# Two-stage graph network: sorted edge aggregation, MLP, normalisation and node updates

A Trainium2 kernel in raw Bass, and a series of changes to it. Each change is traced through the code, then its result is given.

The kernel works through 98 blocks of 512 sorted edges, once for the source side and once for the destination side. For each block the tensor, scalar and vector engines make one record per edge, and the scalar engine stores the records to `recs`. The sync engine loads windows of 250 record rows back, the vector engine compares their keys with `node_of` to build one-hots, and the expanded rows in `p_e` are added to `din` into `dout`, which is stored two blocks at a time to `T` or `out`. A flag `fast`, computed from the group starts and from whether `dst` is in order, chooses, after the source side, between this path and a looped fallback that also redoes the source side's sums in `T`. Hand-placed semaphores order all engines and DMAs, and the buffers turn in rings of two to eight slots.

## The inputs

The reference program's inputs, by name, type and shape:

~~~text
x: float32 [100000, 64]
src: int32 [50000]
dst: int32 [50000]
edge_attr_32: float32 [50000, 32]
L0_gnn_u: float32 [16, 1]
L0_gnn_W1: float32 [97, 128]
L0_gnn_b1: float32 [128]
L0_gnn_W2: float32 [128, 64]
L0_gnn_b2: float32 [64]
L1_gnn_W: float32 [64, 64]
L1_gnn_b: float32 [64]
~~~

## The kernel

This version passes the check below. Parts that the changes do not touch are left out, as marked.

~~~python
from contextlib import ExitStack
import concourse.bass as bass
from concourse import mybir
F32 = mybir.dt.float32
I32 = mybir.dt.int32
U32 = mybir.dt.uint32
BF16 = mybir.dt.bfloat16
F16 = mybir.dt.float16
ALU = mybir.AluOpType
ACT = mybir.ActivationFunctionType
AX = mybir.AxisListType
P = 128
N = 100000
E = 50000
FE = 32
D = 64
HID = 128
EPS = 1e-5
COLS = 512
POS = P * COLS
BT = 4
BLK = BT * P
BLOCKS = -(-E // BLK)
PAIRS = BLOCKS // 2
STEP = 1024
GROUP = 256
Q = STEP // GROUP
WP = 125
WROWS = 2 * WP
AHEAD = 2
REC = 98
KEY = 96
GROUPS = 400
SPAN = 7
PAD = GROUPS * GROUP
LAST = BLOCKS * Q
DUMMY = 2 * BLK
ROWS = N + DUMMY
SPARE = ROWS - BLOCKS * STEP
HALF_E = E // 2
LOW = 15
SPLIT = 507 * P
LOW_TOP = SPLIT + 255
HIGH_ADD = 2 ** 16 + 256 - SPLIT
BIG = 3.4028e38
XRING = 8
RRING = 3
WRING = 4
SRC_REC, SRC_WIN, SRC_HOT, SRC_EXP, SRC_ADD, SRC_PUT = 2, 5, 7, 8, 9, 10
DST_REC, DST_WIN, DST_HOT, DST_EXP, DST_ADD, DST_PUT = 3, 6, 8, 9, 10, 11
assert SPARE % 96 == 0 and BLOCKS % 2 == 0 and N <= BLOCKS * STEP <= ROWS and LAST < GROUPS
assert HALF_E < 2 ** LOW and LOW_TOP < 255 * 256 and PAD + HIGH_ADD < 2 ** 17
assert BT * REC <= SPARE // 96 * D
def valid(n):
    return 0 <= n < BLOCKS
def build(nc, x, src, dst, edge_attr, u, W1, b1, W2, b2, W, b, out):
    T = nc.dram_tensor("node_table", [ROWS, D], F32).ap()
    line = nc.dram_tensor("node_line", [2, POS + 2], F32).ap()
    rows_src = nc.dram_tensor("rows_src", [3, POS], F32).ap()
    rows_dst = nc.dram_tensor("rows_dst", [1, POS], F32).ap()
    recs = [nc.dram_tensor(f"records{s}", [(BLOCKS + 1) * BLK, REC], F32).ap() for s in range(2)]
    with ExitStack() as ctx:
        def sb(name, shape, dt=F32):
            return ctx.enter_context(nc.sbuf_tensor(name, shape, dt))
        def ps(name, shape):
            return ctx.enter_context(nc.psum_tensor(name, shape, F32))
        def sem(name):
            return ctx.enter_context(nc.semaphore(name))
        def several(name, k):
            return [sem(f"{name}_{b_}") for b_ in range(k)]
        def two(name):
            return several(name, 2)
        ident = sb("ident", [P, P])
# ... lines 74 to 82 left out
        flip = sb("flip", [P, 7, P])
        psign_i = sb("psign_i", [P, 1], I32)
        psign = sb("psign", [P, 1])
        eps_t = sb("eps_t", [P, 1])
        guard = sb("guard", [1, 2])
        node_i16 = sb("node_i16", [P, GROUP], I32)
        node_of = sb("node_of", [P, GROUP], F16)
        base_i = sb("base_i", [P, GROUPS], I32)
        base_f = sb("base_f", [P, GROUPS])
        span_f = sb("span_f", [P, SPAN])
        limit_i = sb("limit_i", [P, GROUPS], I32)
        limit = sb("limit", [P, GROUPS])
        pad_rec = sb("pad_rec", [P, SPARE // 96 * D])
# ... lines 96 to 157 left out
        feats = [sb(f"feats{b_}", [96, BLK]) for b_ in range(2)]
        carry = sb("carry", [96, 1])
        hid = [sb(f"hid{b_}", [P, BLK]) for b_ in range(2)]
        rec = [sb(f"rec{b_}", [P, BT, REC]) for b_ in range(RRING)]
        win = [sb(f"win{b_}", [P, Q, 2, REC]) for b_ in range(WRING)]
        rest = [sb(f"rest{b_}", [P, BT, D]) for b_ in range(2)]
        rel = [sb(f"rel{b_}", [P, Q, 2]) for b_ in range(2)]
        oneh = [[sb(f"oneh{s}_{b_}", [P, Q, 2, GROUP], BF16) for b_ in range(2)] for s in range(2)]
        din = [sb(f"din{b_}", [P, 2, BLK]) for b_ in range(2)]
        dout = [sb(f"dout{b_}", [P, 2, BLK]) for b_ in range(2)]
        stat = [sb(f"stat{b_}", [P, BT, 6]) for b_ in range(2)]
        mv = [sb(f"mv{b_}", [P, BT, 2]) for b_ in range(2)]
        sd = [sb(f"sd{b_}", [P, BT]) for b_ in range(2)]
        rstd = [sb(f"rstd{b_}", [P, BT]) for b_ in range(2)]
        nmr = [sb(f"nmr{b_}", [P, BT]) for b_ in range(2)]
        hn = [sb(f"hn{b_}", [P, BT, D]) for b_ in range(2)]
# ... lines 174 to 212 left out
        s_idx = sem("indices_ready")
        s_wts = sem("weights_ready")
        pool_blocks = sem("pool_blocks")
        pe_blocks = sem("pe_blocks")
        sp_steps = sem("sp_steps")
        s_r0 = sem("r0_ready")
        s_preset = sem("windows_preset")
        s_start = sem("src_starts_ready")
        gathered = several("gathered", XRING)
        rows_in = two("rows_in")
        scaled, turned, scanned, feats_ok = sem("scaled"), sem("turned"), sem("scanned"), sem("feats_ok")
        z_ok, hid_ok, m_ok = sem("z_ok"), sem("hid_ok"), sem("m_ok")
        upper_ok, rest_ok, middle_ok, lower_ok = sem("upper_ok"), sem("rest_ok"), sem("middle_ok"), sem("lower_ok")
        rec_out = several("rec_out", RRING)
        win_in = several("win_in", WRING)
        rel_ok, hot_ok, expanded, added = sem("rel_ok"), sem("hot_ok"), sem("expanded"), sem("added")
        d_in = [two(f"dense_in{s}") for s in range(2)]
        d_out = [two(f"dense_out{s}") for s in range(2)]
        stat_ok, var_ok, sd_ok, rstd_ok = sem("stat_ok"), sem("var_ok"), sem("sd_ok"), sem("rstd_ok")
        norm_ok, h_ok, ht_ok, hts_ok = sem("norm_ok"), sem("h_ok"), sem("ht_ok"), sem("hts_ok")
        g_dense_in, g_dense_ok, g_dense_out = two("g_dense_in"), two("g_dense_ok"), two("g_dense_out")
        g_row_in, g_row_ok, g_sent = two("g_row_in"), two("g_row_ok"), two("g_sent")
        g_pad, g_dst_in, g_rows_stored = sem("g_pad"), sem("g_dst_in"), sem("g_rows_stored")
        g_edge, g_source, g_x = sem("g_edge"), sem("g_source"), sem("g_x")
# ... lines 237 to 249 left out
        def as_row(c):
            return c.rearrange("(a n) -> a n", a=1)
        def as_rows(c):
            return c.rearrange("(p j) -> p j", j=COLS)
        def words(tile):
            dims = "p t w" if len(tile.shape) == 3 else "p q a w"
            names = dims.replace("p ", "")
            flat = (tile[:, :, :] if len(tile.shape) == 3 else tile[:, :, :, :]).rearrange(f"{dims} -> p ({names})").bitcast(BF16)
            if len(tile.shape) == 3:
                return flat.rearrange("p (t w) -> p t w", w=2 * REC)
            return flat.rearrange("p (q a w) -> p q a w", a=2, w=2 * REC)
        def delta(k):
            return p_m[k % 2][:, 0:BT * D].rearrange("p (t d) -> p t d", d=D)
        high_half = [t[:, :, :].rearrange("p t d -> p (t d)").bitcast(BF16).rearrange("p (t d w) -> p t d w", t=BT, w=2)[:, :, :, 1] for t in rest]
        rec_words, win_words = [words(t) for t in rec], [words(t) for t in win]
        def rows_of(table, m, blocks=1):
            return table[STEP * m:STEP * (m + blocks), :].rearrange("(q p t) d -> p q (t d)", p=P, t=2)
        def looped_rows(table, m):
            return table[bass.ds(STEP * m, STEP), :].rearrange("(q p t) d -> p q (t d)", p=P, t=2)
        def buf_rows(tile, b_=0):
            return tile[:, b_, :].rearrange("p (q r) -> p q r", q=Q)
        def pair_rows(tile):
            return tile[:, :, :].rearrange("p b (q r) -> p (b q) r", q=Q)
        left = N - (BLOCKS - 1) * STEP - 2 * GROUP
        def rec_rows(side, n, width=REC):
            return recs[side][BLK * n:BLK * (n + 1), :].rearrange("(p t) r -> p (t r)", t=BT)
        @block.sync
        def _(sp):
# ... lines 278 to 303 left out
            for s in range(2):
                sp.dma_start(recs[s][BLOCKS * BLK:, :].rearrange("(p t) r -> p (t r)", t=BT), pad_rec[:, 0:BT * REC]).then_inc(s_tail, 16)
            for t in (T, out):
                sp.dma_start(t[BLOCKS * STEP:ROWS, :].rearrange("(p c) d -> p (c d)", c=SPARE // 96), pad_rec[0:96, 0:SPARE // 96 * D]).then_inc(s_tail, 16)
            def neighbours(side):
                sp.wait_ge(s_line, side + 1)
                sp.dma_start(as_rows(line[side, 1:POS + 1]), nodef[:, :]).then_inc(s_lw, 16)
                sp.dma_start(line[side:side + 1, 0:1], guard[:, 0:1]).then_inc(s_lw, 16)
                sp.dma_start(line[side:side + 1, POS + 1:POS + 2], guard[:, 1:2]).then_inc(s_lw, 16)
                sp.wait_ge(s_lw, 48 * (side + 1))
                sp.dma_start(prev_f[:, :], as_rows(line[side, 0:POS])).then_inc(s_nb, 16)
                sp.dma_start(next_f[:, :], as_rows(line[side, 2:POS + 2])).then_inc(s_nb, 16)
# ... lines 316 to 320 left out
            def load_rows(k):
                if k >= 2:
                    sp.wait_ge(feats_ok, 2 * k - 2)
                for r in range(3):
                    sp.dma_start(c_rows[k % 2][FE * r:FE * (r + 1), :],
                                 rows_src[r, 2 * BLK * k:2 * BLK * (k + 1)].partition_broadcast(FE)).then_inc(rows_in[k % 2], 16)
            def windows(side, m):
                g = BLOCKS * side + m
                at = [sp.value_load(start_row[side][0:1, Q * m + q:Q * m + q + 1], min_val=0, max_val=E) for q in range(Q)]
                for n in range(AHEAD + 1) if m == 0 else [min(m + AHEAD, BLOCKS - 1)]:
                    stored = BLOCKS * side + n
                    sp.wait_ge(rec_out[stored % RRING], 16 * (stored // RRING + 1))
                if g >= WRING:
                    sp.wait_ge(expanded, g - WRING + 1)
                for q in range(Q):
                    sp.dma_start(win[g % WRING][0:WP, q, :, :],
                                 recs[side][bass.ds(at[q], WROWS), :].rearrange("(p a) r -> p a r", a=2)).then_inc(win_in[g % WRING], 16)
            def load_dense(side, k, table):
                if k >= 2 or side == 1:
                    sp.wait_ge(added, BLOCKS * side + max(2 * k - 2, 0))
                if side == 0 and k == PAIRS - 1:
                    sp.dma_start(buf_rows(din[k % 2], 0), rows_of(table, 2 * k)).then_inc(d_in[side][k % 2], 16)
                    sp.dma_start(buf_rows(din[k % 2], 1)[:, 0:2],
                                 x[N - left - 2 * GROUP:N - left, :].rearrange("(q p t) d -> p q (t d)", q=2, t=2)).then_inc(d_in[side][k % 2], 16)
                    sp.dma_start(buf_rows(din[k % 2], 1)[0:left // 2, 2], x[N - left:N, :].rearrange("(p t) d -> p (t d)", t=2)).then_inc(d_in[side][k % 2], 16)
                else:
                    sp.dma_start(pair_rows(din[k % 2]), rows_of(table, 2 * k, 2)).then_inc(d_in[side][k % 2], 16)
            def store_dense(side, k, table):
                sp.wait_ge(added, BLOCKS * side + 2 * k + 2)
                sp.dma_start(rows_of(table, 2 * k, 2), pair_rows(dout[k % 2])).then_inc(d_out[side][k % 2], 16)
            load_rows(0)
            load_rows(1)
            for n in range(BLOCKS + SRC_PUT + 2):
                if n == SRC_WIN:
                    sp.wait_ge(s_preset, WRING)
                    sp.wait_ge(s_tail, 64)
                    sp.wait_ge(s_start, 1)
                if valid(n - SRC_WIN):
                    windows(0, n - SRC_WIN)
                if n % 2 == 0 and n >= 2 and valid(n + 2):
                    load_rows((n + 2) // 2)
                if (n - SRC_HOT) % 2 == 0 and valid(n - SRC_HOT):
                    load_dense(0, (n - SRC_HOT) // 2, x)
                if (n - SRC_PUT - 1) % 2 == 0 and valid(n - SRC_PUT - 1):
                    store_dense(0, (n - SRC_PUT - 1) // 2, T)
            for b_ in range(2):
                sp.wait_ge(d_out[0][b_], 16 * ((PAIRS + 1 - b_) // 2))
            sp.sem_inc(table_ok, 1)
            sp.wait_ge(s_fast, 1)
            with sp.If(sp.value_load(fast[0:1, 0:1], min_val=0, max_val=1)):
                for n in range(BLOCKS + DST_PUT + 2):
                    if valid(n - DST_WIN):
                        windows(1, n - DST_WIN)
                    if (n - DST_HOT) % 2 == 0 and valid(n - DST_HOT):
                        load_dense(1, (n - DST_HOT) // 2, T)
                    if (n - DST_PUT - 1) % 2 == 0 and valid(n - DST_PUT - 1):
                        store_dense(1, (n - DST_PUT - 1) // 2, out)
                for b_ in range(2):
                    sp.wait_ge(d_out[1][b_], 16 * ((PAIRS + 1 - b_) // 2))
            with sp.Else():
                def dense(side, table, to):
                    def step(n):
                        if table is x and isinstance(n, int):
                            sp.dma_start(buf_rows(din[0])[:, 0:2],
                                         x[N - left - 2 * GROUP:N - left, :].rearrange("(q p t) d -> p q (t d)", q=2, t=2)).then_inc(g_dense_in[side], 16)
                            sp.dma_start(buf_rows(din[0])[0:left // 2, 2], x[N - left:N, :].rearrange("(p t) d -> p (t d)", t=2)).then_inc(g_dense_in[side], 16)
                        else:
                            sp.dma_start(buf_rows(din[0]), looped_rows(table, n)).then_inc(g_dense_in[side], 16)
                        sp.wait_ge(g_dense_ok[side], n + 1)
                        sp.dma_start(looped_rows(to, n), buf_rows(dout[0])).then_inc(g_dense_out[side], 16)
                        sp.wait_ge(g_dense_out[side], 16 * (n + 1))
                        sp.sem_inc(sp_steps, 1)
                    with nc.sync.Fori(0, BLOCKS - 1) as n:
                        step(n)
                    step(BLOCKS - 1)
                def load_records(side):
                    with nc.sync.Fori(0, BLOCKS) as n:
                        if side == 0:
                            sp.dma_start(rec[0][:, :, :].rearrange("p t r -> p (t r)"),
                                         recs[side][bass.ds(BLK * n, BLK), :].rearrange("(p t) r -> p (t r)", t=BT)).then_inc(g_row_in[side], 16)
                        else:
                            sp.dma_start(rec[0][:, :, 0:D], recs[side][bass.ds(BLK * n, BLK), 0:D].rearrange("(p t) d -> p t d", t=BT)).then_inc(g_row_in[side], 16)
                        sp.wait_ge(g_sent[side], 16 * BT * (n + 1))
                        sp.sem_inc(sp_steps, 1)
                for slot in range(RRING):
                    sp.wait_ge(rec_out[slot], 16 * ((BLOCKS - 1 - slot) // RRING + 1))
                dense(0, x, T)
                load_records(0)
# ... lines 409 to 420 left out
                with nc.sync.Fori(0, BLOCKS) as n:
                    sp.dma_start(c_rows[0][0:D, 0:BLK], rows_dst[0, bass.ds(BLK * n, BLK)].partition_broadcast(D)).then_inc(g_c, 16)
                    sp.wait_ge(g_rec, n + 1)
                    sp.dma_start(recs[1][bass.ds(BLK * n, BLK), 0:D].rearrange("(p t) d -> p t d", t=BT), whole[:, :, :]).then_inc(g_stored, 16)
                    sp.wait_ge(g_stored, 16 * (n + 1))
                    sp.sem_inc(sp_steps, 1)
                load_records(1)
        @block.gpsimd
        def _(pool):
            g = nc.gpsimd
            step = [0]
            def link(ins):
                step[0] += 1
                ins.then_inc(s_pool, 1)
                pool.wait_ge(s_pool, step[0])
            link(g.iota(pos_i[:, :], [[1, COLS]], base=0, channel_multiplier=COLS))
            link(g.iota(psign_i[:, :], [[1, 1]], base=0, channel_multiplier=1))
            link(g.iota(prow_i[:, :], [[1, P]], base=0, channel_multiplier=0))
            link(g.memset(dn_i[:, :], PAD))
            g.memset(ds_i[:, :], 0).then_inc(s_dpad, 1)
            pool.wait_ge(s_dpad, 1)
            link(g.iota(node_i16[:, :], [[1, 2], [2, P]], base=0, channel_multiplier=0))
            link(g.iota(base_i[:, :], [[GROUP, GROUPS]], base=0, channel_multiplier=0))
            link(g.iota(limit_i[:, :], [[BLK, GROUPS // Q], [0, Q]], base=(AHEAD + 1) * BLK - WROWS, channel_multiplier=0))
            link(g.tensor_copy(node_of[:, :], node_i16[:, :]))
            link(g.tensor_copy(base_f[:, :], base_i[:, :]))
            link(g.tensor_copy(limit[:, :], limit_i[:, :]))
            link(g.tensor_scalar(span_f[:, :], prow_i[:, 0:SPAN], float(GROUP), GROUP - 0.5, ALU.mult, ALU.add))
            link(g.memset(guard[:, :], -1.0))
            link(g.memset(eps_t[:, :], EPS))
# ... lines 451 to 460 left out
            g.affine_select(out=ident[:, :], in_=ident[:, :], compare_op=ALU.not_equal, fill=1.0, base=0,
                                 pattern=[[-1, P]], channel_multiplier=1).then_inc(s_const, 1)
            pool.wait_ge(s_const, 1)
            pool.wait_ge(s_dstl, 96)
            link(g.tensor_copy(dn_f[:, :], dn_i[:, :]))
            g.tensor_copy(ds_f[:, :], ds_i[:, :]).then_inc(s_dplane, 1)
            pool.wait_ge(s_dplane, 1)
            for s in range(2):
                for t in oneh[s]:
                    link(g.memset(t[96:P, :, :, :], 0.0))
                    link(g.memset(t[96:P, :, s, :], 1.0))
            pool.wait_ge(s_wts, 1)
            for r, (t, w) in enumerate(zip(win, win_words)):
                link(g.memset(t[96:P, :, :, :], 0.0))
                link(g.tensor_copy(w[96:P, :, 0, 0:D], c3[0][96:P, :].unsqueeze(1).to_broadcast([P - 96, Q, D])))
                g.tensor_copy(w[96:P, :, 1, 0:D], c3[1][96:P, :].unsqueeze(1).to_broadcast([P - 96, Q, D])).then_inc(s_preset, 1)
                pool.wait_ge(s_preset, r + 1)
            def gather_attr(n):
                if n >= XRING:
                    pool.wait_ge(turned, n - XRING + 1)
                for t in range(BT):
                    g.indirect_dma_start(
                        out=xa[n % XRING][:, t, 0:FE], out_offset=None, in_=edge_attr,
                        in_offset=bass.IndirectOffsetOnAxis(ap=gi[0][:, BT * n + t:BT * n + t + 1], axis=0)).then_inc(gathered[n % XRING], 16)
            def gather_x(n):
                k = BLOCKS + n
                if n < XRING:
                    pool.wait_ge(turned, k - XRING + 1)
                else:
                    pool.wait_ge(h_ok, n - XRING + 1)
                for t in range(BT):
                    g.indirect_dma_start(
                        out=xa[k % XRING][:, t, :], out_offset=None, in_=T,
                        in_offset=bass.IndirectOffsetOnAxis(ap=gi[1][:, BT * n + t:BT * n + t + 1], axis=0)).then_inc(gathered[k % XRING], 16)
            pool.wait_ge(s_idx, 1)
            for n in range(BLOCKS):
                gather_attr(n)
            pool.wait_ge(s_fast, 1)
            with pool.If(pool.value_load(fast[0:1, 0:1], min_val=0, max_val=1)):
                pool.wait_ge(s_dcols, 1)
                pool.wait_ge(table_ok, 1)
                for n in range(BLOCKS):
                    gather_x(n)
            with pool.Else():
                def scatter(side, table):
                    with g.Fori(0, BLOCKS) as n:
                        pool.wait_ge(g_row_ok[side], n + 1)
                        pool.sem_inc(pool_blocks, 1)
                        for t in range(BT):
                            g.indirect_dma_start(
                                out=table, out_offset=bass.IndirectOffsetOnAxis(ap=stage_i[:, t:t + 1], axis=0),
                                in_=whole[:, t, :], in_offset=None, compute_op=ALU.add).then_inc(g_sent[side], 16)
                    pool.wait_ge(g_sent[side], 16 * BT * BLOCKS)
                scatter(0, T)
                with g.Fori(0, BLOCKS) as n:
                    pool.wait_ge(g_edge, n + 1)
                    pool.sem_inc(pool_blocks, 1)
                    for t in range(BT):
                        g.indirect_dma_start(
                            out=source_i[:, t:t + 1], out_offset=None, in_=src.rearrange("(e a) -> e a", a=1),
                            in_offset=bass.IndirectOffsetOnAxis(ap=stage_i[:, t:t + 1], axis=0)).then_inc(g_source, 16)
                    pool.wait_ge(g_source, 16 * BT * (n + 1))
                    pool.sem_inc(pool_blocks, 1)
                    for t in range(BT):
                        g.indirect_dma_start(
                            out=xa[0][:, t, :], out_offset=None, in_=T,
                            in_offset=bass.IndirectOffsetOnAxis(ap=source_i[:, t:t + 1], axis=0)).then_inc(g_x, 16)
                scatter(1, out)
        @block.scalar
# ... lines 530 to 549 left out
            def scale_attr(n):
                act.wait_ge(gathered[n % XRING], 16 * BT * (n // XRING + 1))
                for t in range(BT):
                    last = s.activation(xa[n % XRING][:, t, FE:2 * FE], xa[n % XRING][:, t, 0:FE], ACT.Copy,
                                        scale=share[:, BT * n + t:BT * n + t + 1])
                last.then_inc(scaled, 1)
            def hidden(n):
                act.wait_ge(z_ok, n + 1)
                if n >= 2:
                    act.wait_ge(m_ok, n - 1)
                s.activation(hid[n % 2][:, :], p_z[n % 2][:, :], ACT.Relu, bias=bias_z[:, :]).then_inc(hid_ok, 1)
            def upper(k):
                act.wait_ge(m_ok, k + 1)
                if k >= RRING:
                    act.wait_ge(rec_out[k % RRING], 16 * (k // RRING))
                s.copy(rec_words[k % RRING][:, :, 0:D], delta(k)).then_inc(upper_ok, 1)
            def middle(side, n):
                k = BLOCKS * side + n
                act.wait_ge(rest_ok, k + 1)
                s.copy(rec[k % RRING][:, :, KEY], rn[side][:, BT * n:BT * (n + 1)])
                s.copy(rec_words[k % RRING][:, :, D:2 * D], high_half[k % 2]).then_inc(middle_ok, 1)
            def store_rec(side, n):
                k = BLOCKS * side + n
                act.wait_ge(middle_ok, k + 1)
                act.wait_ge(lower_ok, k + 1)
                s.dma_start(rec_rows(side, n), rec[k % RRING][:, :, :].rearrange("p t r -> p (t r)")).then_inc(rec_out[k % RRING], 16)
# ... lines 576 to 589 left out
            def deviation(n):
                act.wait_ge(var_ok, n + 1)
                s.activation(sd[n % 2][:, :], mv[n % 2][:, :, 1], ACT.Sqrt, bias=eps_t[:, :]).then_inc(sd_ok, 1)
# ... lines 593 to 601 left out
            def take_turned(n):
                act.wait_ge(ht_ok, n + 1)
                if n >= 2:
                    act.wait_ge(m_ok, BLOCKS + n - 1)
                s.copy(agg[n % 2][:, :], p_g[n % 2][:, 0:2 * P]).then_inc(hts_ok, 1)
# ... lines 607 to 631 left out
        def _(dve):
            step = [0]
            v = nc.vector
            def link(ins):
                step[0] += 1
                ins.then_inc(s_v, 1)
                dve.wait_ge(s_v, step[0])
            v.memset(node_i[:, :], PAD).then_inc(s_pad, 1)
# ... lines 640 to 657 left out
            link(v.scalar_tensor_tensor(bias_z[:, :], w1u[:, :], u_s[:, 0:1], b1_s[:, :], ALU.mult, ALU.add))
            v.tensor_scalar(r0[:, :], bias_z[:, :].to_broadcast([P, P]), 0.0, None, ALU.max).then_inc(s_r0, 1)
            v.tensor_scalar(relub[:, :], b_bc[:, :], 0.0, None, ALU.max)
            dve.wait_ge(s_pw, 1)
# ... lines 662 to 667 left out
            def three_parts(row, at):
                link(v.tensor_copy(part_b[0][:, :], row[:, :]))
                link(v.tensor_tensor(part_f[0][:, :], row[:, :], part_b[0][:, :], ALU.subtract))
                link(v.tensor_copy(part_b[1][:, :], part_f[0][:, :]))
                link(v.tensor_tensor(part_f[1][:, :], part_f[0][:, :], part_b[1][:, :], ALU.subtract))
                link(v.tensor_scalar(part_f[1][:, :], part_f[1][:, :], ident[:, at + 2:at + 3], None, ALU.mult))
                link(v.scalar_tensor_tensor(part_f[2][:, :], part_b[1][:, :], ident[:, at + 1:at + 2], part_f[1][:, :], ALU.mult, ALU.add))
                link(v.scalar_tensor_tensor(part_f[1][:, :], part_b[0][:, :], ident[:, at + 0:at + 1], part_f[2][:, :], ALU.mult, ALU.add))
# ... lines 676 to 682 left out
            link(v.tensor_copy(c3[1][:, :], part_f[1][:, :]))
            v.tensor_copy(rowmax[:, :], eps_t[:, :]).then_inc(s_wts, 1)
            def bounds(first_node_i):
                link(v.tensor_scalar(low_node_i[:, 0:1], first_node_i, 8, 8, ALU.logical_shift_right, ALU.logical_shift_left))
                link(v.tensor_copy(low_node[:, :], low_node_i[:, 0:1]))
                v.tensor_scalar(bound[:, :], span_f[:, :], low_node[:, 0:1], None, ALU.add).then_inc(s_bound, 1)
                sides[0] += 1
            def rows_above():
                dve.wait_ge(s_bound, sides[0])
                for k in range(SPAN):
                    v.tensor_scalar(above[:, k, :], base_f[:, :], bound[:, k:k + 1], None, ALU.is_gt)
                dve.wait_ge(s_signs, SPAN * sides[0])
                link(v.tensor_scalar(less[:, 1:SPAN + 1], signs[:, :], 0.5, COLS / 2, ALU.mult, ALU.add))
                v.tensor_tensor(in_group[:, :], less[:, 1:SPAN + 1], less[:, 0:SPAN], ALU.subtract).then_inc(s_above, 1)
            def group_starts(side):
                dve.wait_ge(s_base, sides[0])
                link(v.tensor_copy(start_f[:, :], p_s[side][0:1, 0:GROUPS]))
                within = v.tensor_tensor(start_row[side][:, :], start_f[:, :], limit[0:1, :], ALU.min)
                if side == 0:
                    within.then_inc(s_start, 1)
                last = LAST
                link(v.tensor_tensor(over[:, 0:last], start_f[:, 1:last + 1], start_f[:, 0:last], ALU.subtract))
                v.tensor_scalar(over[:, 0:last], over[:, 0:last], float(WROWS), None, ALU.is_gt)
                link(v.tensor_tensor(over2[:, 0:last], start_f[:, 0:last], limit[0:1, 0:last], ALU.is_gt))
                link(v.tensor_tensor(over[:, 0:last], over[:, 0:last], over2[:, 0:last], ALU.add))
                v.reduce_sum(wrong[0:1, side:side + 1], over[:, 0:last], AX.X)
                link(v.tensor_scalar(wrong[0:1, 4 + side:5 + side], start_f[:, last:last + 1], float(E), None, ALU.not_equal))
            sides = [0]
            def beside_turn(t):
                if t == 0:
# ... lines 713 to 734 left out
            def pairs(tile, d):
                w = tile[:, :].rearrange("p (n t d) -> p n t d", t=2, d=d)
                return w[:, :, 0, :], w[:, :, 1, :]
            def mirror(tile, m):
                w = tile[:, :].rearrange("p (n m) -> p n m", m=m)
                return w[:, :, 0:m // 2], w[:, :, m // 2:m][:, :, ::-1]
            def sort(to_turn, turned_by, beside=lambda t: None):
                keys = [kb, ka]
                half = [ha, hb]
                def finish(ins, last):
                    if last:
                        ins.then_inc(to_turn, 1)
                    else:
                        link(ins)
# ... lines 749 to 817 left out
            def to_columns(tile, turned_):
                return v.tensor_copy(tile[:, :].rearrange("c (n t) -> c t n", t=BT),
                                     turned_[:, :].rearrange("c (t n) -> c t n", n=P))
            def prepare(side, ka, kb):
# ... lines 822 to 824 left out
                if side == 0:
# ... lines 826 to 828 left out
                    link(v.tensor_tensor(kb[:, :], kb[:, :], pos_f[:, :], ALU.mult))
                    v.reduce_max(rowmax[:, :], kb[:, :], AX.X).then_inc(s_tt[side], 1)
                    link(v.memset(pmax[:, 0:1], 0.0))
                    turned_n[side] += 1
                    dve.wait_ge(s_pt[side], turned_n[side])
                    link(v.tensor_copy(prev_f[0:1, 0:P], p_u[0:1, 0:P]))
                    v.tensor_tensor_scan(pmax[0:1, 1:P + 1], prev_f[0:1, 0:P], prev_f[0:1, 0:P], 0.0,
                                         ALU.max, ALU.max).then_inc(s_tt[side], 1)
                    turned_n[side] += 1
                    dve.wait_ge(s_pt[side], turned_n[side])
# ... lines 839 to 868 left out
            def scans(n):
# ... lines 870 to 880 left out
                v.tensor_tensor_scan(f[64:96, :], c[64:96, at:at + BLK], p_g[n % 2][0:32, :], first[64:96],
                                     ALU.min, ALU.max).then_inc(feats_ok, 1)
            def remainder(k):
                dve.wait_ge(upper_ok, k + 1)
                if k >= 2:
                    dve.wait_ge(middle_ok, k - 1)
                v.tensor_tensor(rest[k % 2][:, :, :], delta(k), rec_words[k % RRING][:, :, 0:D], ALU.subtract).then_inc(rest_ok, 1)
            def lower(k):
                dve.wait_ge(rest_ok, k + 1)
                v.tensor_tensor(rec_words[k % RRING][:, :, 2 * D:3 * D], rest[k % 2][:, :, :], high_half[k % 2], ALU.subtract).then_inc(lower_ok, 1)
            def relative(side, m):
                k = BLOCKS * side + m
                dve.wait_ge(win_in[k % WRING], 16 * Q * (k // WRING + 1))
                v.tensor_tensor(rel[k % 2][0:WP, :, :], win[k % WRING][0:WP, :, :, KEY],
                                base_f[0:WP, Q * m:Q * (m + 1)].unsqueeze(2).to_broadcast([WP, Q, 2]),
                                ALU.subtract).then_inc(rel_ok, 1)
            def onehots(side, m):
                k = BLOCKS * side + m
                if m >= 2:
                    dve.wait_ge(expanded, k - 1)
                dve.wait_ge(rel_ok, k + 1)
                for q in range(Q):
                    for a in range(2):
                        last = v.tensor_scalar(oneh[side][m % 2][0:WP, q, a, :], node_of[0:WP, :],
                                               rel[k % 2][0:WP, q, a:a + 1], None, ALU.is_equal)
                last.then_inc(hot_ok, 1)
            def add_dense(side, m):
                k, pair_, b_ = BLOCKS * side + m, m // 2, m % 2
                dve.wait_ge(expanded, k + 1)
                if b_ == 0:
                    dve.wait_ge(d_in[side][pair_ % 2], 16 * (pair_ // 2 + 1) + (32 if side == 0 and pair_ == PAIRS - 1 else 0))
                    if pair_ >= 2:
                        dve.wait_ge(d_out[side][pair_ % 2], 16 * (pair_ // 2))
                if side == 0:
                    ins = v.tensor_tensor(dout[pair_ % 2][:, b_, :], p_e[k % 2][:, :], din[pair_ % 2][:, b_, :], ALU.add)
                else:
                    ins = v.scalar_tensor_tensor(dout[pair_ % 2][:, b_, :], p_e[k % 2][:, :], 0.0, din[pair_ % 2][:, b_, :], ALU.max, ALU.add)
                ins.then_inc(added, 1)
            for n in range(BLOCKS + SRC_ADD):
                if valid(n - SRC_ADD):
                    add_dense(0, n - SRC_ADD)
                if valid(n - SRC_HOT):
                    relative(0, n - SRC_HOT)
# ... lines 924 to 933 left out
                if n == 2:
                    group_starts(0)
                    v.reduce_sum(wrong1[:, :], wrong[:, :], AX.X).then_inc(s_wrong, 1)
                if n == 4:
                    dve.wait_ge(s_wsum, 1)
                    v.tensor_scalar(fast[:, :], p_u[0:1, COLS - 1:COLS], 0.0, None, ALU.is_equal).then_inc(s_fast, 1)
            dve.wait_ge(table_ok, 1)
            dve.wait_ge(s_fast, 1)
            links = step[0]
            with dve.If(dve.value_load(fast[0:1, 0:1], min_val=0, max_val=1)):
                def moments(n):
                    k = BLOCKS + n
                    dve.wait_ge(gathered[k % XRING], 16 * BT * (k // XRING + 1))
                    for t in range(BT):
                        last = v.bn_stats(stat[n % 2][:, t, :], xa[k % XRING][:, t, :])
                    last.then_inc(stat_ok, 1)
                    dve.wait_ge(stat_ok, n + 1)
                    for t in range(BT):
                        last = v.bn_aggr(mv[n % 2][:, t, :], stat[n % 2][:, t, :])
                    last.then_inc(var_ok, 1)
                def norm(n):
                    dve.wait_ge(sd_ok, n + 1)
                    if n >= 2:
                        dve.wait_ge(h_ok, n - 1)
# ... lines 958 to 976 left out
            with dve.Else():
                step[0] = links
                def dense(side, row):
                    def step(n, parts=1):
                        dve.wait_ge(g_dense_in[side], 16 * (n + parts))
                        v.tensor_tensor(dout[0][:, 0, :].rearrange("p (q d) -> p q d", d=D),
                                        din[0][:, 0, :].rearrange("p (q d) -> p q d", d=D),
                                        row[:, :].unsqueeze(1).to_broadcast([P, 2 * BT, D]), ALU.add).then_inc(g_dense_ok[side], 1)
                        dve.wait_ge(g_dense_out[side], 16 * (n + 1))
                        v.tensor_copy(rowmax[:, :], eps_t[:, :])
                    with v.Fori(0, BLOCKS - 1) as n:
                        step(n)
                    step(BLOCKS - 1, parts=2 if side == 0 else 1)
                def stage_rows(side):
                    with v.Fori(0, BLOCKS) as n:
                        dve.wait_ge(g_row_in[side], 16 * (n + 1))
                        if side == 0:
                            v.tensor_tensor(part[:, :, :], rec_words[0][:, :, 0:D], rec_words[0][:, :, D:2 * D], ALU.add).then_inc(g_part, 1)
                            dve.wait_ge(g_part, n + 1)
                            v.tensor_tensor(whole[:, :, :], part[:, :, :], rec_words[0][:, :, 2 * D:3 * D], ALU.add)
                        else:
                            v.tensor_copy(whole[:, :, :], rec[0][:, :, 0:D])
                        v.tensor_copy(stage_i[:, :], sx[:, bass.ds(BT * n, BT)]).then_inc(g_row_ok[side], 1)
                        dve.wait_ge(g_sent[side], 16 * BT * (n + 1))
                        v.tensor_copy(rowmax[:, :], eps_t[:, :])
# ... lines 1002 to 1014 left out
                with v.Fori(0, BLOCKS) as n:
                    v.tensor_copy(stage_i[:, :], gi[1][:, bass.ds(BT * n, BT)]).then_inc(g_edge, 1)
                    dve.wait_ge(g_x, 16 * BT * (n + 1))
                    for t in range(BT):
# ... lines 1019 to 1034 left out
                    dve.wait_ge(g_agg, n + 1)
                    v.tensor_copy(carry[0:D, :], gagg[0:D, BLK - 1:BLK]).then_inc(g_carry, 1)
                    dve.wait_ge(g_y, n + 1)
                    v.scalar_tensor_tensor(whole[:, :, :], p_m[0][:, 0:BT * D].rearrange("p (t d) -> p t d", d=D), 0.0,
                                           relub[:, :].unsqueeze(1).to_broadcast([P, BT, D]),
                                           ALU.max, ALU.subtract).then_inc(g_rec, 1)
                    dve.wait_ge(g_stored, 16 * (n + 1))
                    v.tensor_copy(rowmax[:, :], eps_t[:, :])
# ... lines 1043 to 1046 left out
        def _(pe):
# ... lines 1048 to 1051 left out
            mm(p_t[:, 0:D], r0[:, :], w2_s[:, :], start=True, stop=True)
            tr(p_u[:, 0:D], w_s[:, :], ident[0:D, 0:D]).then_inc(s_pw, 1)
            pe.wait_ge(s_wts, 1)
            def turn(to, of):
                for q in range(BT):
                    last = tr(to[:, q * P:(q + 1) * P], of[:, q * P:(q + 1) * P], ident[:, :])
                return last
            def turn_columns(to, of):
                for t in range(BT):
                    last = tr(to[:, t * P:(t + 1) * P], of[:, t::BT], ident[:, :])
                return last
            def sum_starts(side, nth):
                pe.wait_ge(s_above, nth)
                for k in range(SPAN):
                    last = mm(p_s[side][0:1, 0:GROUPS], in_group[:, k:k + 1], above[:, k, :],
                              start=k == 0, stop=k == SPAN - 1)
                last.then_inc(s_base, 1)
            def sort_turns(to_turn, turned_by, between):
                for t, which in enumerate(turn_from):
                    pe.wait_ge(to_turn, t + 1)
                    last = turn(p_t, key_tiles[which])
                    if t == 13:
                        last = turn(p_u, hb)
                    last.then_inc(turned_by, 1)
                    between(t)
# ... lines 1077 to 1080 left out
            pe.wait_ge(s_tt[0], 15)
            tr(p_u[0:1, 0:P], rowmax[:, :], ident[:, :]).then_inc(s_pt[0], 1)
            pe.wait_ge(s_tt[0], 16)
            mm(p_u[:, 256:257], pmax[0:1, 0:P], one[0:1, 0:1], start=True, stop=True).then_inc(s_pt[0], 1)
            pe.wait_ge(s_tt[0], 17)
            turn_columns(p_t, gidx_f)
            turn_columns(p_u, sorted_in).then_inc(s_pt[0], 1)
            pe.wait_ge(s_tt[0], 18)
            turn_columns(p_t, spare)
            turn_columns(p_u, ha).then_inc(s_pt[0], 1)
            pe.wait_ge(s_idx, 1)
            pe.wait_ge(s_dcols, 1)
            def turn_attr(n):
                pe.wait_ge(scaled, n + 1)
                if n >= 2:
                    pe.wait_ge(feats_ok, n - 1)
                for t in range(BT):
                    last = tr(p_g[n % 2][0:2 * FE, t::BT], xa[n % XRING][:, t, :], ident[:, :])
                last.then_inc(turned, 1)
            def layer1(n):
                pe.wait_ge(feats_ok, n + 1)
                if n >= 2:
                    pe.wait_ge(hid_ok, n - 1)
                mm(p_z[n % 2][:, :], w1_s[:, :], feats[n % 2][:, :], start=True, stop=True).then_inc(z_ok, 1)
            def layer2(n):
                pe.wait_ge(hid_ok, n + 1)
                if n >= 2:
                    pe.wait_ge(rest_ok, n - 1)
                mm(p_m[n % 2][:, 0:BT * D], one_b[0:3, :], nc3[0:3, :, :].rearrange("p q d -> p (q d)"), start=True, stop=False)
                for t in range(BT):
                    last = mm(p_m[n % 2][:, D * t:D * (t + 1)], hid[n % 2][:, t::BT], w2_s[:, :], start=False, stop=t == BT - 1)
                last.then_inc(m_ok, 1)
            def expand(side, m):
                k = BLOCKS * side + m
                pe.wait_ge(hot_ok, k + 1)
                if k >= 2:
                    pe.wait_ge(added, k - 1)
# ... lines 1118 to 1141 left out
                def turn_h(n):
                    pe.wait_ge(h_ok, n + 1)
                    if n >= 2:
                        pe.wait_ge(hts_ok, n - 1)
                    for h in range(2):
                        last = tr(p_g[n % 2][:, P * h:P * (h + 1)], hn[n % 2][:, 2 * h:2 * h + 2, :].rearrange("p t d -> p (t d)"), ident[:, :])
                    last.then_inc(ht_ok, 1)
# ... lines 1149 to 1180 left out
_INS = ['x', 'src', 'dst', 'edge_attr_32', 'L0_gnn_u', 'L0_gnn_W1', 'L0_gnn_b1', 'L0_gnn_W2', 'L0_gnn_b2',
        'L1_gnn_W', 'L1_gnn_b']
def kernel(**inputs):
# ... lines 1184 to 1189 left out
    for name in _INS:
        a = _np.ascontiguousarray(inputs[name])
        arrays[f"in_{name}_dram"] = a
        args.append(nc.dram_tensor(f"in_{name}_dram", a.shape, _mybir.dt.from_np(a.dtype), kind="ExternalInput").ap())
    args.append(nc.dram_tensor("out_dram", (ROWS, D), _mybir.dt.float32, kind="ExternalOutput").ap())
# ... lines 1195 to 1198 left out
~~~

## The check

Each version is built for the chip and then run in the instruction-level simulator with its race detector on. The run must end, and the outputs must be finite and agree with the reference within bounds. A version can fail by a data race (a PSUM bank conflict among them), a semaphore race, a deadlock, NaN or inf, wrong values, a read of memory that it has not written, or a refusal by the build. The simulator fills memory that was never written with NaN and refuses most reads of bytes that still belong to an earlier tile.

## Change 1, to the kernel above

~~~diff
--- before.py
+++ after.py
@@ -86,6 +86,7 @@
         eps_t = sb("eps_t", [P, 1])
         guard = sb("guard", [1, 2])
         node_i16 = sb("node_i16", [P, GROUP], I32)
+        minus_b = sb("minus_b", [P, P], BF16)
         node_of = sb("node_of", [P, GROUP], F16)
         base_i = sb("base_i", [P, GROUPS], I32)
         base_f = sb("base_f", [P, GROUPS])
@@ -216,6 +217,7 @@
         pe_blocks = sem("pe_blocks")
         sp_steps = sem("sp_steps")
         s_r0 = sem("r0_ready")
+        s_neg = sem("minus_made")
         s_preset = sem("windows_preset")
         s_start = sem("src_starts_ready")
         gathered = several("gathered", XRING)
@@ -395,11 +397,8 @@
                     step(BLOCKS - 1)
                 def load_records(side):
                     with nc.sync.Fori(0, BLOCKS) as n:
-                        if side == 0:
-                            sp.dma_start(rec[0][:, :, :].rearrange("p t r -> p (t r)"),
-                                         recs[side][bass.ds(BLK * n, BLK), :].rearrange("(p t) r -> p (t r)", t=BT)).then_inc(g_row_in[side], 16)
-                        else:
-                            sp.dma_start(rec[0][:, :, 0:D], recs[side][bass.ds(BLK * n, BLK), 0:D].rearrange("(p t) d -> p t d", t=BT)).then_inc(g_row_in[side], 16)
+                        sp.dma_start(rec[0][:, :, :].rearrange("p t r -> p (t r)"),
+                                     recs[side][bass.ds(BLK * n, BLK), :].rearrange("(p t) r -> p (t r)", t=BT)).then_inc(g_row_in[side], 16)
                         sp.wait_ge(g_sent[side], 16 * BT * (n + 1))
                         sp.sem_inc(sp_steps, 1)
                 for slot in range(RRING):
@@ -441,7 +440,7 @@
             pool.wait_ge(s_dpad, 1)
             link(g.iota(node_i16[:, :], [[1, 2], [2, P]], base=0, channel_multiplier=0))
             link(g.iota(base_i[:, :], [[GROUP, GROUPS]], base=0, channel_multiplier=0))
-            link(g.iota(limit_i[:, :], [[BLK, GROUPS // Q], [0, Q]], base=(AHEAD + 1) * BLK - WROWS, channel_multiplier=0))
+            link(g.iota(limit_i[:, :], [[BLK, GROUPS // Q], [0, Q]], base=(AHEAD + 1) * BLK, channel_multiplier=0))
             link(g.tensor_copy(node_of[:, :], node_i16[:, :]))
             link(g.tensor_copy(base_f[:, :], base_i[:, :]))
             link(g.tensor_copy(limit[:, :], limit_i[:, :]))
@@ -465,6 +464,8 @@
             link(g.tensor_copy(dn_f[:, :], dn_i[:, :]))
             g.tensor_copy(ds_f[:, :], ds_i[:, :]).then_inc(s_dplane, 1)
             pool.wait_ge(s_dplane, 1)
+            g.tensor_scalar(minus_b[:, :], ident[:, :], -1.0, None, ALU.mult).then_inc(s_neg, 1)
+            pool.wait_ge(s_neg, 1)
             for s in range(2):
                 for t in oneh[s]:
                     link(g.memset(t[96:P, :, :, :], 0.0))
@@ -697,13 +698,13 @@
             def group_starts(side):
                 dve.wait_ge(s_base, sides[0])
                 link(v.tensor_copy(start_f[:, :], p_s[side][0:1, 0:GROUPS]))
-                within = v.tensor_tensor(start_row[side][:, :], start_f[:, :], limit[0:1, :], ALU.min)
+                copied = v.tensor_copy(start_row[side][:, :], start_f[:, :])
                 if side == 0:
-                    within.then_inc(s_start, 1)
+                    copied.then_inc(s_start, 1)
                 last = LAST
                 link(v.tensor_tensor(over[:, 0:last], start_f[:, 1:last + 1], start_f[:, 0:last], ALU.subtract))
                 v.tensor_scalar(over[:, 0:last], over[:, 0:last], float(WROWS), None, ALU.is_gt)
-                link(v.tensor_tensor(over2[:, 0:last], start_f[:, 0:last], limit[0:1, 0:last], ALU.is_gt))
+                link(v.scalar_tensor_tensor(over2[:, 0:last], start_f[:, 0:last], float(WROWS), limit[0:1, 0:last], ALU.add, ALU.is_gt))
                 link(v.tensor_tensor(over[:, 0:last], over[:, 0:last], over2[:, 0:last], ALU.add))
                 v.reduce_sum(wrong[0:1, side:side + 1], over[:, 0:last], AX.X)
                 link(v.tensor_scalar(wrong[0:1, 4 + side:5 + side], start_f[:, last:last + 1], float(E), None, ALU.not_equal))
@@ -937,17 +938,21 @@
                 if n == 4:
                     dve.wait_ge(s_wsum, 1)
                     v.tensor_scalar(fast[:, :], p_u[0:1, COLS - 1:COLS], 0.0, None, ALU.is_equal).then_inc(s_fast, 1)
-            dve.wait_ge(table_ok, 1)
+            for b_ in range(2):
+                dve.wait_ge(d_out[0][b_], 16 * ((PAIRS + 1 - b_) // 2))
+                v.tensor_copy(rowmax[:, :], eps_t[:, :])
             dve.wait_ge(s_fast, 1)
             links = step[0]
             with dve.If(dve.value_load(fast[0:1, 0:1], min_val=0, max_val=1)):
                 def moments(n):
                     k = BLOCKS + n
                     dve.wait_ge(gathered[k % XRING], 16 * BT * (k // XRING + 1))
+                    v.tensor_copy(rowmax[:, :], eps_t[:, :])
                     for t in range(BT):
                         last = v.bn_stats(stat[n % 2][:, t, :], xa[k % XRING][:, t, :])
                     last.then_inc(stat_ok, 1)
                     dve.wait_ge(stat_ok, n + 1)
+                    v.tensor_copy(rowmax[:, :], eps_t[:, :])
                     for t in range(BT):
                         last = v.bn_aggr(mv[n % 2][:, t, :], stat[n % 2][:, t, :])
                     last.then_inc(var_ok, 1)
@@ -1089,6 +1094,7 @@
             turn_columns(p_t, spare)
             turn_columns(p_u, ha).then_inc(s_pt[0], 1)
             pe.wait_ge(s_idx, 1)
+            pe.wait_ge(s_neg, 1)
             pe.wait_ge(s_dcols, 1)
             def turn_attr(n):
                 pe.wait_ge(scaled, n + 1)
~~~

The change drops the `limit` clamp from `start_row`, shifts `limit` and its test, loads whole records in `load_records`, adds `minus_b` with `s_neg`, adds `rowmax` copies, and replaces the vector engine's `table_ok` wait with `d_out[0]` waits. Two things are to be checked: whether every row `windows` reads is stored under its `rec_out` waits, and whether the `d_out[0]` waits cover what `table_ok` covered.

`limit` is now 512m + 1536 for block m, and the test marks `start_f` + 250 > `limit`, which is the earlier start > 512m + 1286 rearranged. For an unmarked start the removed `ALU.min` altered nothing, and its rows end below 512(m + 3). `windows` has waited on `rec_out` up to block `min(m + AHEAD, BLOCKS - 1)`, and rows from 50176 on lie behind `sp.wait_ge(s_tail, 64)`. Those starts are covered.

`store_dense` adds 16 to `d_out[0][k % 2]`: 25 even pairs give 400 and 24 odd pairs give 384. The vector engine waits for these counts, the same ones the sync engine awaits before `sp.sem_inc(table_ok, 1)`. They cover the table.

Each wait is followed by `v.tensor_copy(rowmax[:, :], eps_t[:, :])`, with no increment. The second wait is fed by stores that need `added` at 96 or less, from adds issued before the first copy. It does not show the first copy finished; the Trainium skill's VectorE page says DRAIN is no data-visibility fence. The two writes of `rowmax` race. Both write the same bytes, so a chip would be unharmed.

Verdict: it fails with a data race.

Result: the version failed with a data race.

~~~text
RaceCondition: Single-core race (core 0)
WRITE(rowmax) without proper synchronization with prior op WRITE(rowmax) which is DVE instruction #1903, but this WRITE is only synchronized with DVE instructions through #1902.
Prior Instruction I-21963 : DVE TensorCopy wait:S[dense_out0_0]>=400 out=[dt.float32@rowmax_set:[[1, 128], [1, 1]]] in=[dt.float32@eps_t_set:[[1, 128], [1, 1]]] 
Current Instruction I-21965 : DVE TensorCopy wait:S[dense_out0_1]>=384 out=[dt.float32@rowmax_set:[[1, 128], [1, 1]]] in=[dt.float32@eps_t_set:[[1, 128], [1, 1]]] 
~~~

## Change 2, to the kernel above

~~~diff
--- before.py
+++ after.py
@@ -937,17 +937,21 @@
                 if n == 4:
                     dve.wait_ge(s_wsum, 1)
                     v.tensor_scalar(fast[:, :], p_u[0:1, COLS - 1:COLS], 0.0, None, ALU.is_equal).then_inc(s_fast, 1)
-            dve.wait_ge(table_ok, 1)
+            for b_ in range(2):
+                dve.wait_ge(d_out[0][b_], 16 * ((PAIRS + 1 - b_) // 2))
+                v.tensor_copy(rowmax[:, :], eps_t[:, :])
             dve.wait_ge(s_fast, 1)
             links = step[0]
             with dve.If(dve.value_load(fast[0:1, 0:1], min_val=0, max_val=1)):
                 def moments(n):
                     k = BLOCKS + n
                     dve.wait_ge(gathered[k % XRING], 16 * BT * (k // XRING + 1))
+                    v.tensor_copy(rowmax[:, :], eps_t[:, :])
                     for t in range(BT):
                         last = v.bn_stats(stat[n % 2][:, t, :], xa[k % XRING][:, t, :])
                     last.then_inc(stat_ok, 1)
                     dve.wait_ge(stat_ok, n + 1)
+                    v.tensor_copy(rowmax[:, :], eps_t[:, :])
                     for t in range(BT):
                         last = v.bn_aggr(mv[n % 2][:, t, :], stat[n % 2][:, t, :])
                     last.then_inc(var_ok, 1)
~~~

The change replaces the vector engine's `table_ok` wait with waits on both `d_out[0]` semaphores, each followed by a `rowmax` copy, and adds two such copies in `moments`. Two things are to be checked: whether the `d_out[0]` counts establish all that `table_ok` established for the code after them, and whether the added writes of `rowmax` are ordered against its other readers and writers.

On side 0 `store_dense` adds 16 to `d_out[0][k % 2]` for each of 49 pairs: 25 even ones give 400 and 24 odd ones give 384. The new waits ask for `16 * ((PAIRS + 1 - b_) // 2)`, again 400 and 384. The sync engine waits for the same two counts before `sp.sem_inc(table_ok, 1)`, so every store to `T` that `table_ok` stood for has landed here too.

The loop issues `v.tensor_copy(rowmax[:, :], eps_t[:, :])` after each wait, and neither copy carries `.then_inc`. Only the wait on `d_out[0][1]` stands between them. Its last increment comes from the store of pair 47, issued once `added` reached 96. All 98 adds stand before the first copy in the vector engine's program, so that count cannot show that the copy has finished.

The Trainium skill's VectorE page says the DRAIN between two operations is a start-to-start gap and no data-visibility fence. The second write of `rowmax` is therefore unordered against the first, a data race. Both copies write the bytes of `eps_t`, so only the detector's rule is broken; a chip would hold the same values.

Verdict: it fails with a data race.

Result: the version failed with a data race.

~~~text
RaceCondition: Single-core race (core 0)
WRITE(rowmax) without proper synchronization with prior op WRITE(rowmax) which is DVE instruction #1903, but this WRITE is only synchronized with DVE instructions through #1902.
Prior Instruction I-21961 : DVE TensorCopy wait:S[dense_out0_0]>=400 out=[dt.float32@rowmax_set:[[1, 128], [1, 1]]] in=[dt.float32@eps_t_set:[[1, 128], [1, 1]]] 
Current Instruction I-21963 : DVE TensorCopy wait:S[dense_out0_1]>=384 out=[dt.float32@rowmax_set:[[1, 128], [1, 1]]] in=[dt.float32@eps_t_set:[[1, 128], [1, 1]]] 
~~~

## Change 3, to the kernel above

~~~diff
--- before.py
+++ after.py
@@ -86,7 +86,7 @@
         eps_t = sb("eps_t", [P, 1])
         guard = sb("guard", [1, 2])
         node_i16 = sb("node_i16", [P, GROUP], I32)
-        node_of = sb("node_of", [P, GROUP], F16)
+        node_of = sb("node_of", [P, GROUP], BF16)
         base_i = sb("base_i", [P, GROUPS], I32)
         base_f = sb("base_f", [P, GROUPS])
         span_f = sb("span_f", [P, SPAN])
@@ -899,11 +899,10 @@
                 if m >= 2:
                     dve.wait_ge(expanded, k - 1)
                 dve.wait_ge(rel_ok, k + 1)
-                for q in range(Q):
-                    for a in range(2):
-                        last = v.tensor_scalar(oneh[side][m % 2][0:WP, q, a, :], node_of[0:WP, :],
-                                               rel[k % 2][0:WP, q, a:a + 1], None, ALU.is_equal)
-                last.then_inc(hot_ok, 1)
+                v.tensor_tensor(oneh[side][m % 2][0:WP, :, :, :].rearrange("p q a n -> p (q a) n"),
+                                node_of[0:WP, :].unsqueeze(1).to_broadcast([WP, 2 * Q, GROUP]),
+                                rel[k % 2][0:WP, :, :].rearrange("p q a -> p (q a)").unsqueeze(2).to_broadcast([WP, 2 * Q, GROUP]),
+                                ALU.is_equal).then_inc(hot_ok, 1)
             def add_dense(side, m):
                 k, pair_, b_ = BLOCKS * side + m, m // 2, m % 2
                 dve.wait_ge(expanded, k + 1)
~~~

The change stores `node_of` as BF16 and replaces the eight `tensor_scalar` compares in `onehots` by one `tensor_tensor` over broadcast views of `node_of` and the F32 `rel`. Two things are to be checked: whether every value of `node_of` is exact in BF16 and compares correctly with F32 `rel`, and whether the broadcast views pair each `q`, `a` slice of `oneh` with its own `rel` value.

`node_i16` is filled by an iota with pattern `[[1, 2], [2, P]]`: first 0, 2, up to 254, then 1, 3, up to 255. `link(g.tensor_copy(node_of[:, :], node_i16[:, :]))` casts these to BF16, whose eight significant bits hold every whole number through 255 exactly. `rel` stays F32, so its differences are as exact as before. The Trainium skill's VectorE page gives the engine's compute as FP32, so the BF16 and F32 operands meet in FP32 and `ALU.is_equal` compares the same numbers.

The output view merges `q` and `a` of `[P, Q, 2, GROUP]` into one axis of eight, with index 2q + a. The `rel` view merges the same axes of `[P, Q, 2]` in the same order and repeats each value over the 256 columns. `node_of` repeats its 256 columns over the eight slices. Slice 2q + a thus compares all of `node_of` with `rel[p, q, a]`, as the eight calls did.

Both inputs start at partition 0, in one quadrant. `hot_ok` still rises by one per call, and the waits on `expanded` and `rel_ok` still stand in front.

Verdict: it passes the check.

Result: the version passed the check.

## Change 4, to the kernel above

~~~diff
--- before.py
+++ after.py
@@ -161,7 +161,7 @@
         rec = [sb(f"rec{b_}", [P, BT, REC]) for b_ in range(RRING)]
         win = [sb(f"win{b_}", [P, Q, 2, REC]) for b_ in range(WRING)]
         rest = [sb(f"rest{b_}", [P, BT, D]) for b_ in range(2)]
-        rel = [sb(f"rel{b_}", [P, Q, 2]) for b_ in range(2)]
+        rel = [sb(f"rel{b_}", [P, Q, 2], BF16) for b_ in range(2)]
         oneh = [[sb(f"oneh{s}_{b_}", [P, Q, 2, GROUP], BF16) for b_ in range(2)] for s in range(2)]
         din = [sb(f"din{b_}", [P, 2, BLK]) for b_ in range(2)]
         dout = [sb(f"dout{b_}", [P, 2, BLK]) for b_ in range(2)]
~~~

The change stores `rel` as BF16 instead of F32 and leaves `relative` and the `tensor_scalar` compares in `onehots` as they are. Two things are to be checked: whether `tensor_scalar` accepts a BF16 per-partition scalar from `rel` beside the F16 `node_of`, and whether differences rounded to BF16 in `rel` equal a `node_of` value only for keys that lie inside the group.

`onehots` passes `rel[k % 2][0:WP, q, a:a + 1]`, a 125 by 1 operand, as the only scalar of each `tensor_scalar`. The Trainium skill's page on DVE scalar operands says such a scalar may be BF16 and is converted to fp32 on load, like a stream element. The shared-dtype rule binds two pointer scalars of one instruction, and here there is one. The F16 `node_of` holds 0 to 255 exactly, so the comparison is accepted and takes place between exact fp32 values.

`relative` subtracts `base_f` from the key in FP32 and rounds the result to BF16 at the write. A key inside the group gives 0 to 255, which eight significant bits hold exactly. For a whole-number key above the group the difference is at least 256; 256 is itself a BF16 number, so rounding cannot carry it below. A key below the group gives -1 or less and stays negative.

`PAD` is 400 * 256 = 102400, and BF16 has the exponent range of F32, so its difference from any base that `relative` uses stays finite and at least 2304. The one-hots keep the values that F32 `rel` gave.

Verdict: it passes the check.

Result: the version passed the check.
